# Reordering of the value-projection, landmark and next-batch prefetch steps, with the landmark similarity moved to other PSUM banks and the landmark sums moved to one engine

A Trainium2 kernel in raw Bass, reviewed for correctness before it was run.

## The reference

~~~python
import numpy as np
import jax
import jax.numpy as jnp
def _softmax(x, axis=-1):
    return jax.nn.softmax(x, axis=axis)
def _gelu(x):
    return jax.nn.gelu(x, approximate=True)
def _silu(x):
    return jax.nn.silu(x)
def _sigmoid(x):
    return jax.nn.sigmoid(x)
def _layernorm(x, axis=-1, eps=1e-05):
    m = jnp.mean(x, axis=axis, keepdims=True)
    v = jnp.var(x, axis=axis, keepdims=True)
    return (x - m) / jnp.sqrt(v + eps)
def _scatter_add(tgt, idx, src, axis=0):
    return tgt.at[idx].add(src)
def _segment_sum(src, seg, n):
    return jax.ops.segment_sum(src, seg, n)
kernel_name = 'mk_seq_postln_d1_jaxref_r2_00dda2'
def setup_inputs(seed: int=0):
    np.random.seed(seed)
    _w = jnp.asarray
    def _L0_attn_setup():
        import jax, jax.numpy as jnp
        import numpy as np
        HEADS = 16
        NUM_LANDMARKS = 64
        PINV_ITERS = 6
        D_MODEL = 512
        def _moore_penrose_pinv(x, num_iters):
            m = x.shape[-1]
            I = jnp.eye(m, dtype=x.dtype)
            V = x
            for _ in range(num_iters):
                KV = x @ V
                V = 0.25 * V @ (13.0 * I - KV @ (15.0 * I - KV @ (7.0 * I - KV)))
            return V
        key = jax.random.key(seed)
        k1, k2, k3 = jax.random.split(key, 3)
        b, n, d = (4, 2048, D_MODEL)
        hidden_states = jax.random.normal(k1, (b, n, d), dtype=jnp.float32)
        Wqkv = jax.random.normal(k2, (d, 3 * d), dtype=jnp.float32) * 0.02
        bqkv = jnp.zeros((3 * d,), dtype=jnp.float32)
        Wout = jax.random.normal(k3, (d, d), dtype=jnp.float32) * 0.02
        bout = jnp.zeros((d,), dtype=jnp.float32)
        return {'hidden_states': hidden_states, 'Wqkv': Wqkv, 'bqkv': bqkv, 'Wout': Wout, 'bout': bout}
    _L0_attn_in = _L0_attn_setup()
    def _L0_ffn_setup():
        import jax, jax.numpy as jnp
        import numpy as np
        INT8_MAX = 127.0
        def _absmax_scale(x, axes):
            amax = jnp.max(jnp.abs(x), axis=axes, keepdims=True)
            return jnp.maximum(amax, 1e-12) / INT8_MAX
        key = jax.random.key(seed)
        k1, k2 = jax.random.split(key)
        lhs = jax.random.normal(k1, (4, 4096, 512), dtype=jnp.float32)
        rhs = jax.random.normal(k2, (512, 512), dtype=jnp.float32)
        return {'lhs': lhs, 'rhs': rhs}
    _L0_ffn_in = _L0_ffn_setup()
    _d = {'L0_attn_hidden_states': _L0_attn_in['hidden_states'], 'L0_attn_Wqkv': _L0_attn_in['Wqkv'], 'L0_attn_bqkv': _L0_attn_in['bqkv'], 'L0_attn_Wout': _L0_attn_in['Wout'], 'L0_attn_bout': _L0_attn_in['bout'], 'L0_ffn_rhs': _L0_ffn_in['rhs']}
    _x0 = _d['L0_attn_hidden_states']
    _d['L0_attn_hidden_states'] = jax.random.normal(jax.random.fold_in(jax.random.key(seed), 1), (8, 2048, 512), dtype=_x0.dtype)
    del _x0
    return _d
def reference(L0_attn_hidden_states, L0_attn_Wqkv, L0_attn_bqkv, L0_attn_Wout, L0_attn_bout, L0_ffn_rhs):
    def _L0_attn_ref(hidden_states, Wqkv, bqkv, Wout, bout):
        import jax, jax.numpy as jnp
        import numpy as np
        HEADS = 16
        NUM_LANDMARKS = 64
        PINV_ITERS = 6
        D_MODEL = 512
        def _moore_penrose_pinv(x, num_iters):
            m = x.shape[-1]
            I = jnp.eye(m, dtype=x.dtype)
            V = x
            for _ in range(num_iters):
                KV = x @ V
                V = 0.25 * V @ (13.0 * I - KV @ (15.0 * I - KV @ (7.0 * I - KV)))
            return V
        b, n, d = hidden_states.shape
        h, m = (HEADS, NUM_LANDMARKS)
        dh = d // h
        scale = 1.0 / np.sqrt(dh).astype(np.float32)
        l = n // m
        qkv = hidden_states @ Wqkv + bqkv
        q, k, v = jnp.split(qkv, 3, axis=-1)
        def to_heads(t):
            return t.reshape(b, n, h, dh).transpose(0, 2, 1, 3)
        q, k, v = (to_heads(q), to_heads(k), to_heads(v))
        q = q * scale
        q_l = q.reshape(b, h, m, l, dh).mean(axis=3)
        k_l = k.reshape(b, h, m, l, dh).mean(axis=3)
        sim1 = jnp.einsum('bhid,bhjd->bhij', q, k_l)
        sim2 = jnp.einsum('bhid,bhjd->bhij', q_l, k_l)
        sim3 = jnp.einsum('bhid,bhjd->bhij', q_l, k)
        attn1 = jax.nn.softmax(sim1, axis=-1)
        attn2 = jax.nn.softmax(sim2, axis=-1)
        attn3 = jax.nn.softmax(sim3, axis=-1)
        attn2_inv = _moore_penrose_pinv(attn2, PINV_ITERS)
        out = attn1 @ (attn2_inv @ (attn3 @ v))
        out = out.transpose(0, 2, 1, 3).reshape(b, n, d)
        out = out @ Wout + bout
        return out
    def _L0_ffn_ref(lhs, rhs):
        import jax, jax.numpy as jnp
        import numpy as np
        INT8_MAX = 127.0
        def _absmax_scale(x, axes):
            amax = jnp.max(jnp.abs(x), axis=axes, keepdims=True)
            return jnp.maximum(amax, 1e-12) / INT8_MAX
        lhs_scale = _absmax_scale(lhs, (2,))
        rhs_scale = _absmax_scale(rhs, (0,))
        q_lhs = jnp.clip(jnp.round(lhs / lhs_scale), -INT8_MAX, INT8_MAX).astype(jnp.int8)
        q_rhs = jnp.clip(jnp.round(rhs / rhs_scale), -INT8_MAX, INT8_MAX).astype(jnp.int8)
        acc = jax.lax.dot_general(q_lhs, q_rhs, (((2,), (0,)), ((), ())), preferred_element_type=jnp.int32)
        return acc.astype(jnp.float32) * lhs_scale * rhs_scale
    x = L0_attn_hidden_states
    x = _layernorm(x + _L0_attn_ref(x, L0_attn_Wqkv, L0_attn_bqkv, L0_attn_Wout, L0_attn_bout), axis=-1)
    x = _layernorm(x + _L0_ffn_ref(x, L0_ffn_rhs), axis=-1)
    return x
_drawn_inputs = setup_inputs
def setup_inputs(seed=0):
    import zlib
    import numpy as np
    out = dict(_drawn_inputs(seed))
    spreads = {'L0_attn_bqkv': (0.0, 0.1), 'L0_attn_bout': (0.0, 0.278)}
    factors = {'L0_attn_Wqkv': 6.864}
    for name, (base, spread) in spreads.items():
        noise = np.random.default_rng([zlib.crc32(name.encode()), seed]).standard_normal(out[name].shape)
        drawn = base * np.exp(spread * noise) if base else spread * noise
        out[name] = jnp.asarray(drawn.astype(out[name].dtype))
    for name, factor in factors.items():
        out[name] = (out[name] * factor).astype(out[name].dtype)
    return out
~~~

## The kernel before

This version passed the check below.

Parts that the change does not touch are left out, as marked.

~~~python
from contextlib import ExitStack
import concourse.bass as bass
from concourse import mybir
F32 = mybir.dt.float32
F32R = mybir.dt.float32r
BF16 = mybir.dt.bfloat16
ALU = mybir.AluOpType
ACT = mybir.ActivationFunctionType
X = mybir.AxisListType.X
RMAX = bass.bass_isa.ReduceOp.max
P = 128
BATCH, N, D = 8, 2048, 512
HEADS, LM, DH = 16, 64, 32
ITERS = 6
KC = D // P
TILES = N // P
CH = 4
G = HEADS * DH // P
PAIRS = HEADS // 2
SEG = N // LM
SCALE = float(DH) ** -0.5
EPS = 1e-5
MAGIC = 1.5 * 2.0 ** 23
DUOS = N // 256
FIRST, SECOND, LAST = 0, 1, DUOS - 1
TURNS = DUOS - 3
PINV = ["KT"] + ["AT", "AN", "C", "E", "V"] * ITERS
PINV_ACT = [sum(w in ("KT", "AT", "V") for w in PINV[:k]) for k in range(len(PINV) + 1)]
AHEAD = 8
PINV_DVE = [k - a for k, a in enumerate(PINV_ACT)]
def phase1_steps():
    pinv = list(enumerate(PINV))
    def inverse():
        return [("PINV", *pinv.pop(0))] if pinv else []
    steps = []
    for c in range(1, CH):
        xt = [("XT", t) for t in range(max(4 * c, AHEAD), 4 * c + 4)]
        steps += xt[:-1] + [("K", 0, c - 1)] + xt[-1:]
    steps += [("V", 0, 0), ("LM",), ("K", 0, CH - 1), ("VT", 0, 0), ("LMT",)]
    steps += [("V", 0, 1), ("VT", 0, 1), ("SIM2",)]
    for c in range(CH):
        steps += [("S", 0, c), ("M", 0, c)]
    steps += [("V", 0, 2), ("MAX", 0)] + inverse() + [("EXP", 0, c) for c in range(CH)] + [("VT", 0, 2)]
    for p in range(PAIRS):
        g, more = p // 2, p + 1 < PAIRS
        yt = [("YT", p - 1)] if p else []
        sims = [[("S", p + 1, c), ("M", p + 1, c)] if more else [] for c in range(CH)]
        top = [("MAX", p + 1)] if more else []
        exps = [("EXP", p + 1, c) for c in range(CH)] if more else []
        if p % 2:
            if more:
                fill = [[("K", g + 1, c)] for c in range(CH)]
# ... lines 53 to 69 left out
STEPS = phase1_steps()
RING = [s for s in STEPS if s[0] in ("K", "V", "VT", "ET", "YT")]
WORK_BANK = {s: n % 2 for n, s in enumerate(RING)}
WORK_LAST = {s: RING[n - 2] if n >= 2 else None for n, s in enumerate(RING)}
DVE_BATCH, DVE_LOOP = 132, 12
POOL_BATCH, POOL_LOOP = 96, 12
CONSTANTS = 14
class Chain:
    def __init__(self, engine, sem, batch, per_batch):
        self.engine, self.sem, self.start = engine, sem, batch * per_batch
        self.n, self.loop = 0, 0
# ... lines 81 to 85 left out
    def __call__(self, instruction):
        self.n += 1
        instruction.then_inc(self.sem, 1)
        self.engine.wait_ge(self.sem, self.start + self.loop + self.n)
def build(nc, x_in, wqkv, bqkv, wout, bout, rhs, out):
    ctx = ExitStack()
    with ctx:
        def sb(name, shape, dt=F32, stack=ctx):
            return stack.enter_context(nc.sbuf_tensor(name, shape, dt))
        def ps(name, cols):
            return ctx.enter_context(nc.psum_tensor(name, [P, cols], F32))
        def sem(name):
            return ctx.enter_context(nc.semaphore(name))
        XH, XL = (sb(n, [P, KC, N], F32R) for n in ("XH", "XL"))
        WQH, WQL, WKH, WKL = (sb(n, [P, KC, D], F32R) for n in ("WQH", "WQL", "WKH", "WKL"))
        WSH, WSL = (sb(n, [P, KC, D], F32R) for n in ("WSH", "WSL"))
        QRHS = sb("QRHS", [P, KC, D], BF16)
        RSC = sb("RSC", [P, D])
        BOUT = sb("BOUT", [P, D])
        IDENT = sb("IDENT", [P, P])
        EYE = sb("EYE", [P, LM])
        BIAS = sb("BIAS", [P, 3 * G])
        KLH, KLL, QLH, QLL = (sb(n, [P, G, 256], F32R) for n in ("KLH", "KLL", "QLH", "QLL"))
        MX = sb("MX", [P, 2, HEADS])
        SM = sb("SM", [P, 2, HEADS])
        STAT = sb("STAT", [P, 4, 6])
        MV = sb("MV", [P, 4, 2])
        RSTD = sb("RSTD", [P, 4])
        NMR = sb("NMR", [P, 4])
        HALF = sb("HALF", [P, 1])
        EPSILON = sb("EPSILON", [P, 1])
        ZERO = sb("ZERO", [P, 1])
        TINY = sb("TINY", [P, 2])
        MAG = sb("MAG", [P, 2])
        SQ = sb("SQ", [P, 2])
        SQI = sb("SQI", [P, 2])
        AMAX = sb("AMAX", [P, 2])
        with ExitStack() as start:
            RAWW = sb("RAWW", [P, KC, 3 * D], F32, start)
            RAWO = sb("RAWO", [P, KC, D], F32, start)
            RAWR = sb("RAWR", [P, KC, D], F32, start)
            RAMAX = sb("RAMAX", [P, D], F32, start)
            RALL = sb("RALL", [P, D], F32, start)
            RINV = sb("RINV", [P, D], F32, start)
        with ExitStack() as phase1:
            KTH, KTL = (sb(n, [P, N], F32R, phase1) for n in ("KTH", "KTL"))
            VH, VL = (sb(n, [P, TILES, P], F32R, phase1) for n in ("VH", "VL"))
            E3 = sb("E3", [P, N], F32, phase1)
            VST = sb("VST", [P, D], F32, phase1)
            XS = sb("XS", [P, KC, LM], F32, phase1)
            XSB = sb("XSB", [P, KC, 2 * LM], F32R, phase1)
            LMS = sb("LMS", [P, 2 * G, LM], F32, phase1)
            YS = sb("YS", [P, P], F32, phase1)
            ETB = sb("ETB", [P, 2, 4, 2 * P], F32R, phase1)
            KN, VTI, ATI, T1, T2 = (sb(n, [P, PAIRS, LM], F32, phase1) for n in ("KN", "VTI", "ATI", "T1", "T2"))
            Y = sb("Y", [P, PAIRS, DH], F32, phase1)
            MC = sb("MC", [P, CH], F32, phase1)
# ... lines 143 to 148 left out
        with ExitStack() as phase2:
            MH, ML = (sb(n, [P, PAIRS, P], F32R, phase2) for n in ("MH", "ML"))
            QH, QL = (sb(n, [P, G, 256], F32R, phase2) for n in ("QH", "QL"))
            PR = sb("PR", [P, 2, HEADS * LM], F32, phase2)
            ATH, ATL = (sb(n, [P, PAIRS, 256], F32R, phase2) for n in ("ATH", "ATL"))
            OH, OL = (sb(n, [P, G, 256], F32R, phase2) for n in ("OH", "OL"))
            XR = sb("XR", [P, 2, D], F32, phase2)
            YB = sb("YB", [P, 2, D], F32, phase2)
            X1 = sb("X1", [P, 2, D], F32, phase2)
            ZB = sb("ZB", [P, 2, D], F32, phase2)
            QT = sb("QT", [P, 2, KC, P], BF16, phase2)
        SBANK = ps("SBANK", 2048)
        WORK = [ps("WORK0", 512), ps("WORK1", 512)]
        EB = [ps("EB0", 512), ps("EB1", 512)]
        AVB, PIB = EB
        wv_d = [nc.dram_tensor(f"wv_split{n}", [P, KC, D], F32).ap() for n in range(2)]
        wo_d = [nc.dram_tensor(f"wo_split{n}", [P, KC, D], F32).ap() for n in range(2)]
# ... lines 166 to 168 left out
        r_max, r_all, const_done, start_done = (sem(n) for n in ("r_max", "r_all", "const_done", "start_done"))
        x_loaded = [sem(f"x_loaded{s}") for s in range(4)]
        xr_loaded = [sem(f"xr_loaded{s}") for s in range(2)]
        stored = [sem(f"stored{s}") for s in range(2)]
        w_loaded = sem("w_loaded")
        xt_ready, xt_hi, xt_lo, xs_done, xs_hi, xs_lo = (sem(n) for n in (
            "xt_ready", "xt_hi", "xt_lo", "xs_done", "xs_hi", "xs_lo"))
        k_ready, k_hi, k_lo = (sem(n) for n in ("k_ready", "k_hi", "k_lo"))
        v_ready, v_out, vt_ready, vt_hi, vt_lo = (sem(n) for n in ("v_ready", "v_out", "vt_ready", "vt_hi", "vt_lo"))
        lm_ready, lm_copied, lmt_ready, lm_out, lm_sum, lm_hi, lm_lo = (sem(n) for n in (
            "lm_ready", "lm_copied", "lmt_ready", "lm_out", "lm_sum", "lm_hi", "lm_lo"))
        sim2_ready, sim2_sub, sim2_exp, kn_done = (sem(n) for n in ("sim2_ready", "sim2_sub", "sim2_exp", "kn_done"))
        pinv_ready, pinv_act, pinv_dve = (sem(n) for n in ("pinv_ready", "pinv_act", "pinv_dve"))
        s_ready, s_max, s_exp = (sem(n) for n in ("s_ready", "s_max", "s_exp"))
        et_ready, et_hi, et_lo = (sem(n) for n in ("et_ready", "et_hi", "et_lo"))
        av_ready, yc_act, yc_dve, yt_ready, y_done = (sem(n) for n in (
            "av_ready", "yc_act", "yc_dve", "yt_ready", "y_done"))
        m_ready, m_zero, m_hi, m_lo = (sem(n) for n in ("m_ready", "m_zero", "m_hi", "m_lo"))
        q_ready, q_hi, q_lo = (sem(n) for n in ("q_ready", "q_hi", "q_lo"))
        b_ready, b_sub, b_exp, b_sum, b_norm = (sem(n) for n in ("b_ready", "b_sub", "b_exp", "b_sum", "b_norm"))
# ... lines 189 to 196 left out
        def m_block(m, q, h):
            r = slice(64 * h, 64 * h + 64)
            at = 64 * q + 32 * h
            return (m[r].rearrange("p (g q) c -> p g q c", q=2)[:, :, q, at:at + DH],
                    PIB[r, 0:PAIRS * DH].rearrange("p (g q d) -> p g q d", g=G, q=2)[:, :, q, :])
        def spread(ap, rows, a, n):
            return ap.rearrange("p (a o) -> p a o", o=1).to_broadcast([rows, a, n])
        def settle_dve():
# ... lines 205 to 211 left out
        def _(sp):
            sp.dma_start(RAWW[:], wqkv.rearrange("(c p) n -> p c n", p=P)).then_inc(raw_in, 16)
            sp.dma_start(RAWO[:], wout.rearrange("(c p) n -> p c n", p=P)).then_inc(raw_in, 16)
            sp.dma_start(RAWR[:], rhs.rearrange("(c p) n -> p c n", p=P)).then_inc(raw_in, 16)
            sp.dma_start(BIAS[:], bqkv.rearrange("(t p) -> p t", p=P), allow_slow_non_contiguous=True).then_inc(raw_in, 16)
            sp.dma_start(BOUT[:], bout.rearrange("(a d) -> a d", a=1).to_broadcast([P, D])).then_inc(raw_in, 16)
            for n, (dram, count) in enumerate(((wo_d, 1), (wv_d, 4))):
# ... lines 219 to 224 left out
            def load_x(b, t, tile):
                if t >= 4:
                    sp.wait_ge(xt_ready, tile + (1 - 4))
                sp.dma_start(XR1[:, t % 4, :], x_t[bass.ds(tile, 1)].rearrange("a p d -> p (a d)")
                             ).then_inc(x_loaded[t % 4], 16)
            def batch(b, last):
                tiles_before = b * TILES if last else sp.snap(b * TILES)
                for t in range(AHEAD, TILES):
# ... lines 233 to 240 left out
                def load(i):
                    for s in range(2):
                        t = b * TILES + i * 2 + s
                        sp.wait_ge(y_read, b * TILES + (i * 2 + s - 1 if i is not FIRST else 0))
                        sp.dma_start(XR[:, s, :], x_t[bass.ds(t, 1)].rearrange("a p d -> p (a d)")
                                     ).then_inc(xr_loaded[s], 16)
# ... lines 247 to 350 left out
        def _(pe):
            def mm3(out_ap, lh, ll, rh, rl, start, stop):
                nc.tensor.matmul(out_ap, lh, rh, start=start, stop=False)
                nc.tensor.matmul(out_ap, lh, rl, start=False, stop=False)
# ... lines 355 to 366 left out
            def batch(b, last):
                def work(step_):
                    last = WORK_LAST[step_]
                    if last is not None:
                        kind, *at = last
                        if kind in ("K", "V", "VT"):
                            pe.wait_ge({"K": k_lo, "V": v_out, "VT": vt_lo}[kind], b * (G * CH) + at[0] * CH + at[1] + 1)
                        elif kind == "ET":
                            pe.wait_ge(et_lo, b * (PAIRS * CH) + at[0] * CH + at[1] + 1)
                        else:
                            pe.wait_ge(y_done, b * PAIRS + at[0] + 1)
                    return WORK[WORK_BANK[step_]]
                def queries(i, half):
                    if half == 0 and i is not FIRST:
                        pe.wait_ge(b_sub, b * TILES + i * 2 - 1)
# ... lines 382 to 399 left out
                for st in STEPS:
# ... lines 401 to 430 left out
                    elif kind == "LM":
                        pe.wait_ge(xs_lo, b + 1)
                        for q, (wh, wl) in enumerate(((WQH, WQL), (WKH, WKL))):
                            for kc in range(KC):
                                for w in (wh, wl):
                                    mm = nc.tensor.matmul(SBANK[:, q * 512:(q + 1) * 512], XSB[:, kc, :], w[:, kc, :],
                                                          start=kc == 0 and w is wh, stop=kc == KC - 1 and w is wl)
                        mm.then_inc(lm_ready, 1)
                    elif kind == "LMT":
                        pe.wait_ge(lm_copied, (b + 1) * 2)
                        for m in range(2 * G):
                            src = (T1, T2)[m // G][:].rearrange("p a m -> p (a m)")
                            mm = nc.tensor.transpose(SBANK[:, 1024 + m * P:1024 + (m + 1) * P],
                                                     src[:, (m % G) * P:(m % G + 1) * P], IDENT[:])
                        mm.then_inc(lmt_ready, 1)
                    elif kind == "SIM2":
                        pe.wait_ge(lm_lo, b * 8 + 8)
                        for p in range(PAIRS):
                            cols = slice((p % 2) * P, (p % 2) * P + P)
                            mm = mm3(SBANK[:, p * P:(p + 1) * P], QLH[:, p // 2, cols], QLL[:, p // 2, cols],
                                     KLH[:, p // 2, cols], KLL[:, p // 2, cols], True, True)
                        mm.then_inc(sim2_ready, 1)
                    elif kind == "S":
                        _, p, c = st
                        g = p // 2
                        pe.wait_ge(k_lo, b * (G * CH) + g * CH + c + 1)
                        if p == 0:
                            pe.wait_ge(sim2_sub, b + 1)
                        else:
                            pe.wait_ge(s_exp, b * (PAIRS * CH) + (p - 1) * CH + c + 1)
                        cols, toks = slice((p % 2) * P, (p % 2) * P + P), slice(c * 512, (c + 1) * 512)
                        mm3(SBANK[:, toks], QLH[:, g, cols], QLL[:, g, cols], KTH[:, toks], KTL[:, toks],
                            True, True).then_inc(s_ready, 1)
                    elif kind == "ET":
                        _, p, c = st
                        w = work(st)
                        pe.wait_ge(s_exp, b * (PAIRS * CH) + p * CH + c + 1)
                        for k in range(4):
# ... lines 469 to 520 left out
                def step(i, new, mid, old):
                    def turn(s):
                        w = WORK[s]
                        if mid:
# ... lines 525 to 562 left out
                            if s == 0:
                                pe.wait_ge(b_sub, b * TILES + i * 2 + 2)
                            pe.wait_ge(b_norm, b * TILES + i * 2 + s + 1)
                        for k in range(4):
                            p = 4 * half + k
                            mm = nc.tensor.transpose(w[:, k * P:(k + 1) * P], PR[:, s, p * P:(p + 1) * P], IDENT[:])
                        mm.then_inc(c_ready, 1)
                    if new and i is not FIRST:
                        sims(i, 0)
                    if old:
                        turn(0)
                    if new and i is not FIRST:
                        sims(i, 1)
                    if old:
                        turn(1)
                        ffn(0)
                    if mid:
                        attend(0)
                        attend(1)
                    if old:
                        ffn(1)
                    if new and i is not LAST:
                        queries(i + 1, 0)
                    if mid:
# ... lines 587 to 611 left out
        def _(act):
# ... lines 613 to 619 left out
            act.wait_ge(start_done, 1)
            def x_hi(b, t):
                act.wait_ge(xt_ready, b * TILES + t + 1)
                nc.scalar.copy(XH[:, :, t * P:(t + 1) * P],
                               SBANK[:, (t % 4) * 512:(t % 4 + 1) * 512].rearrange("p (c k) -> p c k", c=KC)
                               ).then_inc(xt_hi, 1)
            def batch(b, last):
                def queries(i, half):
                    act.wait_ge(q_ready, (b * DUOS + i) * 2 + half + 1)
                    if half == 0 and i is not FIRST:
                        act.wait_ge(b_ready, b * TILES + i * 2)
                    for k in range(2):
                        g = 2 * half + k
                        nc.scalar.activation(QH[:, g, :], SBANK[:, half * 512 + k * 256:half * 512 + (k + 1) * 256],
                                             ACT.Identity, bias=BIAS[:, g:g + 1]).then_inc(q_hi, 1)
                def exps(i, s):
                    act.wait_ge(b_sub, b * TILES + i * 2 + s + 1)
                    nc.scalar.activation(PR[:, s, :], PR[:, s, :], ACT.Exp, scale=SCALE).then_inc(b_exp, 1)
                for st in STEPS:
                    kind = st[0]
                    w = WORK[WORK_BANK[st]] if st in WORK_BANK else None
                    if kind == "XT":
                        t = st[1]
                        x_hi(b, t)
                        if t == TILES - 1:
                            act.wait_ge(xs_done, (b + 1) * TILES)
                            nc.scalar.copy(XSB[:, :, 0:LM], XS[:]).then_inc(xs_hi, 1)
                    elif kind == "K":
                        _, g, c = st
                        act.wait_ge(k_ready, b * (G * CH) + g * CH + c + 1)
                        nc.scalar.activation(KTH[:, c * 512:(c + 1) * 512], w[:], ACT.Identity,
                                             bias=BIAS[:, G + g:G + g + 1]).then_inc(k_hi, 1)
                    elif kind == "V":
                        _, g, c = st
# ... lines 654 to 656 left out
                        nc.scalar.activation(VST[:], w[:], ACT.Identity,
                                             bias=BIAS[:, 2 * G + g:2 * G + g + 1]).then_inc(v_out, 1)
                    elif kind == "VT":
                        _, g, c = st
                        act.wait_ge(vt_ready, b * (G * CH) + g * CH + c + 1)
                        nc.scalar.copy(VH[:, 4 * c:4 * c + 4, :], w[:].rearrange("p (k d) -> p k d", k=4)
                                       ).then_inc(vt_hi, 1)
                    elif kind == "LM":
                        for s in range(2):
                            act.wait_ge(stored[s], b * (16 * DUOS))
                        act.wait_ge(lm_ready, b + 1)
                        for q, dst in enumerate((T1, T2)):
                            nc.scalar.copy(dst[:], SBANK[:, q * 512:(q + 1) * 512].rearrange("p (a m) -> p a m", m=LM)
                                           ).then_inc(lm_copied, 1)
                    elif kind == "LMT":
                        act.wait_ge(lmt_ready, b + 1)
                        for m in range(2 * G):
                            nc.scalar.activation(LMS[:, m, :], SBANK[:, 1024 + m * P:1024 + m * P + LM], ACT.Identity,
                                                 bias=BIAS[:, m:m + 1], scale=1.0 / SEG).then_inc(lm_out, 1)
                        act.wait_ge(lm_sum, b + 1)
                        for q, hi in enumerate((QLH, KLH)):
                            for i in range(4):
                                r = slice(32 * i, 32 * i + 32)
                                nc.scalar.copy(hi[r, :, i * LM:(i + 1) * LM], LMS[r, q * G:(q + 1) * G, :]
                                               ).then_inc(lm_hi, 1)
                    elif kind == "SIM2":
                        act.wait_ge(sim2_sub, b + 1)
                        nc.scalar.activation(KN[:], KN[:], ACT.Exp, scale=SCALE).then_inc(sim2_exp, 1)
                    elif kind == "PINV" and st[2] in ("KT", "AT", "V"):
                        _, k, what = st
                        act.wait_ge(pinv_ready, b * len(PINV) + k + 1)
                        out_ = ATI if what == "AT" else VTI
                        nc.scalar.activation(out_[:], PIB[:].rearrange("p (q m) -> p q m", q=PAIRS), ACT.Identity,
                                             scale=0.25 if what == "V" else 1.0).then_inc(pinv_act, 1)
                    elif kind == "EXP":
                        _, p, c = st
# ... lines 693 to 723 left out
                def step(i, new, mid, old):
                    def quantised(s):
                        act.wait_ge(ft_ready, b * TILES + (i - 2) * 2 + s + 1)
                        act.wait_ge(f_ready, b * TILES + (i - 2) * 2)
                        nc.scalar.activation(QT[:, s, :, :], WORK[s][:].rearrange("p (c k) -> p c k", c=KC),
                                             ACT.Identity, bias=MAG[:, 1:2]).then_inc(qt_done, 1)
                    def attended(half):
                        act.wait_ge(d_ready, (b * DUOS + i - 1) * 2 + half + 1)
# ... lines 732 to 734 left out
                    def second_norm(s):
                        act.wait_ge(z_rstd, b * TILES + (i - 2) * 2 + s + 1)
                        nc.scalar.activation(ZB[:, s, :], ZB[:, s, :], ACT.Identity, bias=NMR[:, 2 + s:3 + s],
                                             scale=RSTD[:, 2 + s:3 + s]).then_inc(o_done, 1)
                    def store(s):
                        t = b * TILES + (i - 2) * 2 + s
# ... lines 741 to 743 left out
                    def first_norm(s):
# ... lines 745 to 748 left out
                        nc.scalar.activation(X1[:, s, :], YB[:, s, :], ACT.Identity, bias=NMR[:, s:s + 1],
                                             scale=RSTD[:, s:s + 1]).then_inc(x1_done, 1)
                    def rounded(s):
                        act.wait_ge(q_scale, b * TILES + (i - 1) * 2 + s + 1)
                        nc.scalar.activation(YB[:, s, :], X1[:, s, :], ACT.Identity, bias=MAG[:, 0:1],
                                             scale=SQI[:, s:s + 1]).then_inc(u_done, 1)
                    def turned(s, half):
                        w = WORK[half][:] if s else SBANK[:, (2 + half) * 512:(3 + half) * 512]
# ... lines 757 to 771 left out
                    if old and not mid and not last:
                        x_hi(b + 1, 4)
                        x_hi(b + 1, 5)
                    if old:
                        second_norm(0)
                        second_norm(1)
                    if old and not mid and not last:
                        x_hi(b + 1, 6)
                        x_hi(b + 1, 7)
                    if mid:
                        first_norm(0)
                    if old:
                        store(0)
                        store(1)
                    if mid:
                        first_norm(1)
                        rounded(0)
                    if new and i is not LAST:
                        queries(i + 1, 1)
                    if new:
                        turned(0, 0)
                        turned(0, 1)
                    if mid:
                        rounded(1)
                    if new:
                        turned(1, 0)
                        turned(1, 1)
                    elif mid and not last:
                        for t in range(4):
                            x_hi(b + 1, t)
                step(FIRST, True, False, False)
                step(SECOND, True, True, False)
                with act.Fori(0, TURNS) as j:
                    step(j + 2, True, True, True)
                step(LAST, True, True, True)
                step(DUOS, False, True, True)
                step(DUOS + 1, False, False, True)
            for t in range(AHEAD):
                x_hi(0, t)
# ... lines 811 to 814 left out
        def _(dve):
# ... lines 816 to 819 left out
            for n, (lo, hi, raw) in enumerate(((WSL, WSH, RAWO[:]), (WQL, WQH, RAWW[:, :, 0:D]),
                                               (WKL, WKH, RAWW[:, :, D:2 * D]), (WSL, WSH, RAWW[:, :, 2 * D:3 * D]))):
                dve.wait_ge(w_hi, n + 1)
                nc.vector.tensor_tensor(lo[:], raw, hi[:].bitcast(F32), sub).then_inc(w_lo, 1)
            first = Chain(dve, rhs_own, 0, 0)
            dve.wait_ge(r_all, 1)
# ... lines 826 to 829 left out
            first(nc.vector.tensor_scalar(RAWR[:], RAWR[:], MAGIC, None, ALU.add))
            nc.vector.tensor_scalar(QRHS[:], RAWR[:], -MAGIC, None, ALU.add).then_inc(start_done, 1)
            dve.wait_ge(const_done, CONSTANTS)
            dve.wait_ge(w_kept, 64)
            dve.wait_ge(start_done, 1)
            def x_lo(b, t):
                w = SBANK[:, (t % 4) * 512:(t % 4 + 1) * 512]
                dve.wait_ge(xt_hi, b * TILES + t + 1)
                nc.vector.tensor_tensor(XL[:, :, t * P:(t + 1) * P], w.rearrange("p (c k) -> p c k", c=KC),
                                        XH[:, :, t * P:(t + 1) * P].bitcast(F32), sub).then_inc(xt_lo, 1)
                nc.vector.tensor_reduce(XS[:, :, t * 4:(t + 1) * 4],
                                        w.rearrange("p (c s j) -> p c s j", c=KC, j=SEG), X, ALU.add
                                        ).then_inc(xs_done, 1)
            def batch(b, last):
                link = Chain(dve, dve_own, b, DVE_BATCH)
                def queries(i, half):
                    dve.wait_ge(q_hi, (b * DUOS + i) * 4 + 2 * half + 2)
                    for k in range(2):
# ... lines 848 to 851 left out
                def shift(i, s):
# ... lines 853 to 858 left out
                    nc.vector.tensor_tensor(PR[:, s, :].rearrange("p (h m) -> p h m", m=LM), sims,
                                            spread(MX[:, s, :], P, HEADS, LM), sub).then_inc(b_sub, 1)
                for st in STEPS:
                    kind = st[0]
# ... lines 863 to 871 left out
                    elif kind == "K":
                        _, g, c = st
                        toks = slice(c * 512, (c + 1) * 512)
                        dve.wait_ge(k_hi, b * (G * CH) + g * CH + c + 1)
                        nc.vector.scalar_tensor_tensor(KTL[:, toks], w[:], BIAS[:, G + g:G + g + 1],
                                                       KTH[:, toks].bitcast(F32), ALU.add, sub).then_inc(k_lo, 1)
                    elif kind == "VT":
                        _, g, c = st
                        dve.wait_ge(vt_hi, b * (G * CH) + g * CH + c + 1)
                        nc.vector.tensor_tensor(VL[:, 4 * c:4 * c + 4, :], w[:].rearrange("p (k d) -> p k d", k=4),
                                                VH[:, 4 * c:4 * c + 4, :].bitcast(F32), sub).then_inc(vt_lo, 1)
                    elif kind == "LMT":
                        dve.wait_ge(lm_out, (b + 1) * (2 * G))
                        nc.vector.scalar_tensor_tensor(LMS[:], SBANK[:, 1024:2048].rearrange("p (m k) -> p m k", k=P)[:, :, LM:P],
                                                       1.0 / SEG, LMS[:], ALU.mult, ALU.add).then_inc(lm_sum, 1)
                        for q, (lo, hi) in enumerate(((QLL, QLH), (KLL, KLH))):
                            for i in range(4):
                                r = slice(32 * i, 32 * i + 32)
                                dve.wait_ge(lm_hi, b * 8 + 4 * q + i + 1)
                                nc.vector.tensor_tensor(lo[r, :, i * LM:(i + 1) * LM], LMS[r, q * G:(q + 1) * G, :],
                                                        hi[r, :, i * LM:(i + 1) * LM].bitcast(F32), sub
                                                        ).then_inc(lm_lo, 1)
                    elif kind == "SIM2":
                        for s in range(2):
                            dve.wait_ge(stored[s], b * (16 * DUOS))
                        dve.wait_ge(sim2_ready, b + 1)
                        blocks = [(slice(64 * h, 64 * h + 64),
                                   SBANK[64 * h:64 * h + 64, 0:PAIRS * P].rearrange("p (q m) -> p q m", q=PAIRS)
                                   [:, :, 64 * h:64 * h + 64]) for h in range(2)]
                        for r, sims2 in blocks:
                            link(nc.vector.tensor_reduce(MX2[r, :], sims2, X, ALU.max))
                        for r, sims2 in blocks:
                            ins = nc.vector.tensor_tensor(KN[r], sims2, spread(MX2[r, :], 64, PAIRS, LM), sub)
                        ins.then_inc(sim2_sub, 1)
                        dve.wait_ge(sim2_exp, b + 1)
                        link(nc.vector.tensor_reduce(SM2[:], KN[:], X, ALU.add))
                        link(nc.vector.reciprocal(SM2[:], SM2[:]))
                        nc.vector.tensor_tensor(KN[:], KN[:], spread(SM2[:], P, PAIRS, LM), ALU.mult).then_inc(kn_done, 1)
                    elif kind == "PINV" and st[2] in ("AN", "C", "E"):
                        _, k, what = st
                        dve.wait_ge(pinv_ready, b * len(PINV) + k + 1)
                        out_, times = {"AN": (T1, 7.0), "C": (T2, 15.0), "E": (T1, 13.0)}[what]
                        nc.vector.scalar_tensor_tensor(out_[:], EYE[:].rearrange("p (a m) -> p a m", a=1).to_broadcast([P, PAIRS, LM]),
                                                       times, PIB[:].rearrange("p (q m) -> p q m", q=PAIRS),
                                                       ALU.mult, sub).then_inc(pinv_dve, 1)
                    elif kind == "M":
                        _, p, c = st
# ... lines 919 to 927 left out
                    elif kind == "ET":
                        _, p, c = st
                        dve.wait_ge(et_hi, b * (PAIRS * CH) + p * CH + c + 1)
                        nc.vector.tensor_tensor(ETB[:, c % 2, :, P:2 * P], w[:].rearrange("p (k m) -> p k m", k=4),
                                                ETB[:, c % 2, :, 0:P].bitcast(F32), sub).then_inc(et_lo, 1)
                    elif kind == "YC":
                        p = st[1]
                        dve.wait_ge(yc_act, b * PAIRS + p + 1)
                        nc.vector.tensor_tensor(YS[:], YS[:], AVB[:, P:2 * P], ALU.add).then_inc(yc_dve, 1)
                    elif kind == "YT":
                        p = st[1]
# ... lines 939 to 942 left out
                        for h in range(2):
                            r, at = slice(64 * h, 64 * h + 64), 64 * (p % 2) + 32 * h
                            ins = nc.vector.tensor_scalar(Y[r, p, :], w[r, at:at + DH], R3S[r, p:p + 1], None, ALU.mult)
                        ins.then_inc(y_done, 1)
                    elif kind == "Q":
                        queries(FIRST, st[1])
                    elif kind == "SIM1":
                        shift(FIRST, st[1])
                    elif kind == "MFIN":
                        for q in range(2):
                            for h in range(2):
                                dve.wait_ge(m_hi, b * 4 + 4)
                                dst, src = m_block(ML, q, h)
                                ins = nc.vector.tensor_tensor(dst, src, m_block(MH, q, h)[0].bitcast(F32), sub)
                        ins.then_inc(m_lo, 1)
                def step(i, new, mid, old):
                    def sums(s):
                        dve.wait_ge(b_exp, b * TILES + i * 2 + s + 1)
                        link(nc.vector.tensor_reduce(SM[:, s, :], PR[:, s, :].rearrange("p (h m) -> p h m", m=LM),
# ... lines 962 to 969 left out
                    def scaled(s):
# ... lines 971 to 974 left out
                        nc.vector.scalar_tensor_tensor(ZB[:, s, :], EB[s][:], SQ[:, s:s + 1], RSC[:],
                                                       ALU.mult, ALU.mult).then_inc(z_read, 1)
                    def second_stats(s):
                        dve.wait_ge(z_sum, b * TILES + (i - 2) * 2 + s + 1)
# ... lines 979 to 981 left out
                    def first_stats(s):
# ... lines 983 to 985 left out
                        if i is not SECOND:
                            dve.wait_ge(ft_ready, t - 1)
                        nc.vector.tensor_tensor(YB[:, s, :], EB[s][:], XR[:, s, :], ALU.add).then_inc(y_read, 1)
                        dve.wait_ge(y_read, t + 1)
                        link(nc.vector.bn_stats(STAT[:, s, :], YB[:, s, :]))
# ... lines 991 to 999 left out
                    def turned(s, half):
# ... lines 1001 to 1003 left out
                        nc.vector.tensor_tensor(ATL[:, at[0], at[1]], w.rearrange("p (k m) -> p k m", k=4),
                                                ATH[:, at[0], at[1]].bitcast(F32), sub).then_inc(c_lo, 1)
                    if new and i is not FIRST:
                        shift(i, 0)
# ... lines 1008 to 1021 left out
                    if old and not mid and not last:
                        x_lo(b + 1, 4)
                        x_lo(b + 1, 5)
                    if old:
                        second_stats(0)
                        second_stats(1)
                    if old and not mid and not last:
                        x_lo(b + 1, 6)
                        x_lo(b + 1, 7)
                    if mid:
                        first_stats(0)
                        first_stats(1)
                        scales(0)
                        scales(1)
                    if new:
                        if i is not LAST:
                            queries(i + 1, 1)
                        for s in range(2):
                            for half in range(2):
                                turned(s, half)
                    elif mid and not last:
                        for t in range(4):
                            x_lo(b + 1, t)
                step(FIRST, True, False, False)
                step(SECOND, True, True, False)
                link.enter(DVE_LOOP)
                with dve.Fori(0, TURNS) as j:
                    link.loop = j * DVE_LOOP
                    step(j + 2, True, True, True)
                link.leave(TURNS)
                step(LAST, True, True, True)
# ... lines 1053 to 1060 left out
_INS = ["L0_attn_hidden_states", "L0_attn_Wqkv", "L0_attn_bqkv", "L0_attn_Wout", "L0_attn_bout", "L0_ffn_rhs"]
def kernel(**inputs):
# ... lines 1063 to 1068 left out
    for name in _INS:
        a = _np.ascontiguousarray(inputs[name])
        arrays[f"in_{name}_dram"] = a
        args.append(nc.dram_tensor(f"in_{name}_dram", a.shape, _mybir.dt.from_np(a.dtype), kind="ExternalInput").ap())
    args.append(nc.dram_tensor("out_0_dram", (BATCH, N, D), F32, kind="ExternalOutput").ap())
# ... lines 1074 to 1077 left out
~~~

## The change

The change shortens the serial stretch around the landmark computation and fills gaps at batch and duo boundaries. The landmark similarity goes to the two idle EB banks, so the first pair's scores can start in SBANK without waiting for it. Both halves of the landmark mean and the bias are summed on the Vector engine, which removes eight small ScalarE activations and a semaphore. Value-projection chunks run earlier, and the query evacuations and next-batch tile splits are spread between the normalisation steps.

~~~diff
--- before.py
+++ after.py
@@ -35,13 +35,13 @@
     steps = []
     for c in range(1, CH):
         xt = [("XT", t) for t in range(max(4 * c, AHEAD), 4 * c + 4)]
         steps += xt[:-1] + [("K", 0, c - 1)] + xt[-1:]
-    steps += [("V", 0, 0), ("LM",), ("K", 0, CH - 1), ("VT", 0, 0), ("LMT",)]
-    steps += [("V", 0, 1), ("VT", 0, 1), ("SIM2",)]
+    steps += [("V", 0, 0), ("LM",), ("K", 0, CH - 1), ("LMT",), ("VT", 0, 0)]
+    steps += [("V", 0, 1), ("VT", 0, 1), ("V", 0, 2), ("SIM2",), ("VT", 0, 2)]
     for c in range(CH):
         steps += [("S", 0, c), ("M", 0, c)]
-    steps += [("V", 0, 2), ("MAX", 0)] + inverse() + [("EXP", 0, c) for c in range(CH)] + [("VT", 0, 2)]
+    steps += [("V", 0, 3), ("MAX", 0)] + inverse() + [("EXP", 0, c) for c in range(CH)] + [("VT", 0, 3)]
     for p in range(PAIRS):
         g, more = p // 2, p + 1 < PAIRS
         yt = [("YT", p - 1)] if p else []
         sims = [[("S", p + 1, c), ("M", p + 1, c)] if more else [] for c in range(CH)]
@@ -174,10 +174,10 @@
         xt_ready, xt_hi, xt_lo, xs_done, xs_hi, xs_lo = (sem(n) for n in (
             "xt_ready", "xt_hi", "xt_lo", "xs_done", "xs_hi", "xs_lo"))
         k_ready, k_hi, k_lo = (sem(n) for n in ("k_ready", "k_hi", "k_lo"))
         v_ready, v_out, vt_ready, vt_hi, vt_lo = (sem(n) for n in ("v_ready", "v_out", "vt_ready", "vt_hi", "vt_lo"))
-        lm_ready, lm_copied, lmt_ready, lm_out, lm_sum, lm_hi, lm_lo = (sem(n) for n in (
-            "lm_ready", "lm_copied", "lmt_ready", "lm_out", "lm_sum", "lm_hi", "lm_lo"))
+        lm_ready, lm_copied, lmt_ready, lm_sum, lm_hi, lm_lo = (sem(n) for n in (
+            "lm_ready", "lm_copied", "lmt_ready", "lm_sum", "lm_hi", "lm_lo"))
         sim2_ready, sim2_sub, sim2_exp, kn_done = (sem(n) for n in ("sim2_ready", "sim2_sub", "sim2_exp", "kn_done"))
         pinv_ready, pinv_act, pinv_dve = (sem(n) for n in ("pinv_ready", "pinv_act", "pinv_dve"))
         s_ready, s_max, s_exp = (sem(n) for n in ("s_ready", "s_max", "s_exp"))
         et_ready, et_hi, et_lo = (sem(n) for n in ("et_ready", "et_hi", "et_lo"))
@@ -446,18 +446,16 @@
                     elif kind == "SIM2":
                         pe.wait_ge(lm_lo, b * 8 + 8)
                         for p in range(PAIRS):
                             cols = slice((p % 2) * P, (p % 2) * P + P)
-                            mm = mm3(SBANK[:, p * P:(p + 1) * P], QLH[:, p // 2, cols], QLL[:, p // 2, cols],
+                            mm = mm3(EB[p // 4][:, (p % 4) * P:(p % 4 + 1) * P], QLH[:, p // 2, cols], QLL[:, p // 2, cols],
                                      KLH[:, p // 2, cols], KLL[:, p // 2, cols], True, True)
                         mm.then_inc(sim2_ready, 1)
                     elif kind == "S":
                         _, p, c = st
                         g = p // 2
                         pe.wait_ge(k_lo, b * (G * CH) + g * CH + c + 1)
-                        if p == 0:
-                            pe.wait_ge(sim2_sub, b + 1)
-                        else:
+                        if p:
                             pe.wait_ge(s_exp, b * (PAIRS * CH) + (p - 1) * CH + c + 1)
                         cols, toks = slice((p % 2) * P, (p % 2) * P + P), slice(c * 512, (c + 1) * 512)
                         mm3(SBANK[:, toks], QLH[:, g, cols], QLL[:, g, cols], KTH[:, toks], KTL[:, toks],
                             True, True).then_inc(s_ready, 1)
@@ -568,13 +566,12 @@
                             mm = nc.tensor.transpose(w[:, k * P:(k + 1) * P], PR[:, s, p * P:(p + 1) * P], IDENT[:])
                         mm.then_inc(c_ready, 1)
                     if new and i is not FIRST:
                         sims(i, 0)
-                    if old:
-                        turn(0)
                     if new and i is not FIRST:
                         sims(i, 1)
                     if old:
+                        turn(0)
                         turn(1)
                         ffn(0)
                     if mid:
                         attend(0)
@@ -668,12 +665,8 @@
                         for q, dst in enumerate((T1, T2)):
                             nc.scalar.copy(dst[:], SBANK[:, q * 512:(q + 1) * 512].rearrange("p (a m) -> p a m", m=LM)
                                            ).then_inc(lm_copied, 1)
                     elif kind == "LMT":
-                        act.wait_ge(lmt_ready, b + 1)
-                        for m in range(2 * G):
-                            nc.scalar.activation(LMS[:, m, :], SBANK[:, 1024 + m * P:1024 + m * P + LM], ACT.Identity,
-                                                 bias=BIAS[:, m:m + 1], scale=1.0 / SEG).then_inc(lm_out, 1)
                         act.wait_ge(lm_sum, b + 1)
                         for q, hi in enumerate((QLH, KLH)):
                             for i in range(4):
                                 r = slice(32 * i, 32 * i + 32)
@@ -777,29 +770,34 @@
                         second_norm(1)
                     if old and not mid and not last:
                         x_hi(b + 1, 6)
                         x_hi(b + 1, 7)
+                    ahead = mid and not new and not last
                     if mid:
                         first_norm(0)
+                    if ahead:
+                        x_hi(b + 1, 0)
+                    if new and i is not LAST:
+                        queries(i + 1, 1)
                     if old:
                         store(0)
                         store(1)
                     if mid:
                         first_norm(1)
                         rounded(0)
-                    if new and i is not LAST:
-                        queries(i + 1, 1)
+                    if ahead:
+                        x_hi(b + 1, 1)
                     if new:
                         turned(0, 0)
                         turned(0, 1)
                     if mid:
                         rounded(1)
                     if new:
                         turned(1, 0)
                         turned(1, 1)
-                    elif mid and not last:
-                        for t in range(4):
-                            x_hi(b + 1, t)
+                    if ahead:
+                        x_hi(b + 1, 2)
+                        x_hi(b + 1, 3)
                 step(FIRST, True, False, False)
                 step(SECOND, True, True, False)
                 with act.Fori(0, TURNS) as j:
                     step(j + 2, True, True, True)
@@ -880,11 +878,14 @@
                         dve.wait_ge(vt_hi, b * (G * CH) + g * CH + c + 1)
                         nc.vector.tensor_tensor(VL[:, 4 * c:4 * c + 4, :], w[:].rearrange("p (k d) -> p k d", k=4),
                                                 VH[:, 4 * c:4 * c + 4, :].bitcast(F32), sub).then_inc(vt_lo, 1)
                     elif kind == "LMT":
-                        dve.wait_ge(lm_out, (b + 1) * (2 * G))
-                        nc.vector.scalar_tensor_tensor(LMS[:], SBANK[:, 1024:2048].rearrange("p (m k) -> p m k", k=P)[:, :, LM:P],
-                                                       1.0 / SEG, LMS[:], ALU.mult, ALU.add).then_inc(lm_sum, 1)
+                        dve.wait_ge(lmt_ready, b + 1)
+                        sums = SBANK[:, 1024:2048].rearrange("p (m k) -> p m k", k=P)
+                        link(nc.vector.scalar_tensor_tensor(LMS[:], sums[:, :, 0:LM], 1.0 / SEG,
+                                                            spread(BIAS[:, 0:2 * G], P, 2 * G, LM), ALU.mult, ALU.add))
+                        nc.vector.scalar_tensor_tensor(LMS[:], sums[:, :, LM:P], 1.0 / SEG, LMS[:], ALU.mult, ALU.add
+                                                       ).then_inc(lm_sum, 1)
                         for q, (lo, hi) in enumerate(((QLL, QLH), (KLL, KLH))):
                             for i in range(4):
                                 r = slice(32 * i, 32 * i + 32)
                                 dve.wait_ge(lm_hi, b * 8 + 4 * q + i + 1)
@@ -894,15 +895,16 @@
                     elif kind == "SIM2":
                         for s in range(2):
                             dve.wait_ge(stored[s], b * (16 * DUOS))
                         dve.wait_ge(sim2_ready, b + 1)
-                        blocks = [(slice(64 * h, 64 * h + 64),
-                                   SBANK[64 * h:64 * h + 64, 0:PAIRS * P].rearrange("p (q m) -> p q m", q=PAIRS)
-                                   [:, :, 64 * h:64 * h + 64]) for h in range(2)]
-                        for r, sims2 in blocks:
-                            link(nc.vector.tensor_reduce(MX2[r, :], sims2, X, ALU.max))
-                        for r, sims2 in blocks:
-                            ins = nc.vector.tensor_tensor(KN[r], sims2, spread(MX2[r, :], 64, PAIRS, LM), sub)
+                        blocks = [(slice(64 * h, 64 * h + 64), slice(4 * k, 4 * k + 4),
+                                   EB[k][64 * h:64 * h + 64, :].rearrange("p (q m) -> p q m", q=4)[:, :, 64 * h:64 * h + 64])
+                                  for k in range(2) for h in range(2)]
+                        for r, pairs, sims2 in blocks:
+                            top = nc.vector.tensor_reduce(MX2[r, pairs], sims2, X, ALU.max)
+                        link(top)
+                        for r, pairs, sims2 in blocks:
+                            ins = nc.vector.tensor_tensor(KN[r, pairs, :], sims2, spread(MX2[r, pairs], 64, 4, LM), sub)
                         ins.then_inc(sim2_sub, 1)
                         dve.wait_ge(sim2_exp, b + 1)
                         link(nc.vector.tensor_reduce(SM2[:], KN[:], X, ALU.add))
                         link(nc.vector.reciprocal(SM2[:], SM2[:]))
@@ -1027,21 +1029,26 @@
                         second_stats(1)
                     if old and not mid and not last:
                         x_lo(b + 1, 6)
                         x_lo(b + 1, 7)
+                    ahead = mid and not new and not last
                     if mid:
                         first_stats(0)
                         first_stats(1)
+                    if ahead:
+                        x_lo(b + 1, 0)
+                    if mid:
                         scales(0)
+                    if new and i is not LAST:
+                        queries(i + 1, 1)
+                    if mid:
                         scales(1)
                     if new:
-                        if i is not LAST:
-                            queries(i + 1, 1)
                         for s in range(2):
                             for half in range(2):
                                 turned(s, half)
-                    elif mid and not last:
-                        for t in range(4):
+                    if ahead:
+                        for t in range(1, 4):
                             x_lo(b + 1, t)
                 step(FIRST, True, False, False)
                 step(SECOND, True, True, False)
                 link.enter(DVE_LOOP)
~~~

## The check

The check is the build for the chip, then a run in the instruction-level simulator with its race detector on. The run must end, and the outputs must be finite and agree with the reference within bounds. The ways it can end:

A. it passes
B. a data race: two accesses to the same memory (SBUF, PSUM or DRAM) that nothing orders, a PSUM bank conflict among them
C. a semaphore race: a wait that different increments can meet, or an increment or clear that is not ordered with a wait and can change what the wait sees
D. deadlock or hang: instructions wait on each other for ever, whether the build finds the cycle, the simulator stops, or the run times out
E. NaN or inf turns up in an output or on the way
F. wrong values: finite, but they differ from the reference by more than the check allows
G. a read of memory that was never written or still holds another tile's data, or an access out of bounds
H. the build refuses the kernel: no space, an operand or instruction that the hardware rules do not allow, or a check of the builder such as low-precision accumulation
I. the chip stops the program with an error

## The review, before the run

**EB banks under SIM2 (new writer).** PE now writes `EB[p // 4]`, which earlier held the previous batch's phase 2 results.
- PE first passes `pe.wait_ge(lm_lo, b * 8 + 8)`. DVE raises `lm_lo` after its last `z_read` of the previous batch, and only after `lm_hi` from ACT. Readers on both engines are therefore behind it.
- After SIM2, DVE reads EB up to `sim2_sub`. PINV "KT" needs normalised KN, and `kn_done` follows `sim2_sub`. ET and AV of pair 0 follow `s_exp`, which ACT raises after its own `sim2_sub` wait.
- Eight pairs of 128 columns fill two 512-column banks exactly. Each accumulation group closes before the next `start` in its bank.

**Dropped `sim2_sub` wait before S(0, c).** The scores overwrite all of SBANK. Banks 0 and 1 were last read by the `lm_copied` copies, which PE awaited at LMT. Banks 2 and 3 were last read by DVE's two LMT sums, which precede `lm_lo`. S(0, 0) follows SIM2 on PE, so it is covered.

**LMS.** DVE is now the first writer.
- By the allocation sizes, LMS (45–47 KiB into the shared region) lies over OL.
- DVE waits `lmt_ready`; PE had waited `lm_copied`; ACT had waited `stored`. All three are closed transitively.
- The second sum reads LMS after the first, and `link(` waits between them. ACT's copies still wait `lm_sum`.
- Each sum has one PSUM input. `spread(BIAS[:, 0:2 * G], P, 2 * G, LM)` gives [128, 8, 64], matching the output, with the same per-block bias as before.

**Chain count.** `DVE_BATCH` stays 132. LMT adds one `link`, and SIM2's maximum goes from two to one. The four reductions share the wait on the last one. Multi-instruction groups with one increment already passed before (KN, Y, MFIN), so in-order DVE completion is accepted. The loop's 12 links are untouched.

**WORK ring.** The start becomes K00 K01 K02 V00 K03 VT00 V01 VT01 V02 VT02 V03 VT03. V02 waits `v_out` 2, VT02 waits `vt_lo` 2, V03 waits `v_out` 3, and VT03 waits `vt_lo` 3. Each producer is earlier in every engine's order. The single VST buffer also works: V03 needs VT02 read, and PE does VT02 before V03.

**Step DUOS.**
- ACT now runs first_norm(0), x_hi 0, stores, first_norm(1), rounded(0), x_hi 1, rounded(1), x_hi 2 and 3. DVE runs both first_stats, x_lo 0, both scales, x_lo 1–3.
- x_lo 0 needs x_hi 0, which needs first_norm(0) and thus first_stats(0). rounded(0) needs scales(0), which needs x_lo 0. There is no cycle if PE's next-batch transposes follow only the projections.
- XS (42–43 KiB) overlies OH. Both first_stats read the projection result, so PE has finished reading OH before x_lo 0 writes.

**Loop queries.** ACT's `queries(i + 1, 1)` precedes first_norm(1), and DVE's precedes scales(1). Neither PE's queries nor ACT's copies depend on those. QH reuse is still guarded by the `b_ready` wait in half 0. On PE, `turn(0)` after `sims(i, 1)` only delays WORK[0]; the scores use SBANK.

**Numerics.** Only the order of one bias addition changes.

**Least trusted.** V(0, 3) is now in the prologue, but the code that emitted it earlier is in the elided pair loop, which the change does not touch. The loop must skip steps already listed. A fixed emission would duplicate it and, unless the elided lines refuse that, give 17 `v_ready` increments per batch against waits that count 16. The deliberate move of both V and VT suggests the skip exists. Second is the unseen place of PE's next-batch transposes: if they waited on `rounded`, the new order would hang.

Chances: A 0.78, B 0.06, C 0.03, D 0.06, E 0.01, F 0.03, G 0.01, H 0.02, I 0.00.

Forecast: A.

## The result

The version passed the check.

## Which parts matter

Each of these was run through the same check:

- the change without its part at lines 39 to 179 (from `steps += [("V", 0, 0), ("LM",), ("K", 0, CH - 1), ("VT", 0, 0), ("LMT"`) of the kernel before: passed the check

## Why

**SIM2 in the EB banks.**
- PE writes pair p to `EB[p // 4]`, columns `(p % 4) * P`. DVE reads `EB[k]` with `slice(4 * k, 4 * k + 4)`, so the indices match, and 4 x 128 = 512 columns fill one bank.
- The old contents are done with. PE first passes `pe.wait_ge(lm_lo, b * 8 + 8)`, and DVE raises `lm_lo` behind its last EB read of the previous batch. The `lm_hi` waits place ACT's earlier work before it too.
- Dropping `pe.wait_ge(sim2_sub, b + 1)` before S(0, c) is sound only because SIM2 left SBANK. Had SIM2 stayed at `SBANK[:, p * P:(p + 1) * P]`, S(0, 0) could overwrite scores that DVE was still reducing (not run).
- The earlier SBANK readers are closed. PE passed `lm_copied` for banks 0 and 1. Both DVE sums over banks 2 and 3 precede `lm_lo`.

**Landmark sums on DVE.**
- The second sum reads LMS, which the first wrote; `link(` puts a wait between them.
- `BIAS[:, 0:2 * G]` holds eight columns, q blocks then k blocks, the order of `m` in LMT.
- The formula is unchanged: first half / 32 plus bias, then second half / 32. SEG is 2048 / 64 = 32, so the scale is a power of two.
- Each instruction has one PSUM input. Fusing both halves into one instruction would be wrong on the chip: the Trainium skill's PSUM page says a second PSUM tensor input is read as zeros.

**Chain count.** LMT gains one `link`, and SIM2's maximum goes from two to one, so `DVE_BATCH` stays at 132. With 131 calls, `assert link.n == DVE_BATCH` would stop the trace; without it, the first wait of the second batch would ask for 133 with only 132 posted, a hang. With 133 calls, the same assert would stop the trace; without it, later batches' waits could be met early, by one more increment in each batch. Neither was run.

**End of batch, step DUOS.**
- ACT order: first_norm(0), x_hi 0, first_norm(1), rounded(0), x_hi 1, rounded(1), x_hi 2 and 3. DVE order: first_stats(0), first_stats(1), x_lo 0, scales(0), scales(1), x_lo 1 to 3.
- Only x_lo 0 stands before scales(0), and only x_hi 0 stands before rounded(0). If x_lo 1 also stood before scales(0), DVE would wait there for `xt_hi` of tile 1. ACT raises that after rounded(0), and rounded(0) waits for `q_scale`. By its name `q_scale` comes from scales(0), which would be behind the stuck x_lo 1: a cycle (not run).
- By the declared sizes, XS at 42 to 43 KiB of the shared region lies over `OH[:, 2, :]`. Tile 0 writes floats 0–3, 64–67, 128–131 and 192–195 there, touching the columns of both tiles of the duo. Placing x_lo 0 after both first_stats, which read the projection out of EB, keeps PE's OH reads ahead of it.

**Queries in the loop.** ACT's `queries(i + 1, 1)` precedes first_norm(1), and DVE's follows scales(0) and precedes scales(1). Had ACT's been put after rounded(1), with DVE's before scales(1), each engine would have waited for the other (not run).

**Step order.** The ring's start becomes K, K, K, V, K, VT, V, VT, V, VT, V, VT, and each entry from the third on waits on the one two places back, which all engines meet earlier. The run that kept the old step order passed, and so did the whole change. V(0, 3) is in the prologue list only in the new order, and the pair loop's text is the same in both, so that loop presumably skips what is already listed.

**Not settled.** The other parts were not run apart. PE's place for the next batch's transposes, `scales`, and several waits are left out; that they fit follows only from the pass.

## On a chip

The pass says nothing of the time saved, which is the point of the reordering. On a chip, the single wait after the fourth SIM2 maximum covers the three before it if the Vector engine finishes its instructions in order; the Trainium skill's PSUM page states that its queue is strict FIFO. No run on a chip is shown.

## The review in hindsight

The forecast was right. What decided it was tracing each removed wait to another one: `lm_lo` and `lm_copied` for SBANK and EB, `lmt_ready` for LMS, and the two orders in step DUOS checked against each other for a cycle. The note that XS lies over OH and that both first_stats precede x_lo 0 was the finest of these.

One statement is wrong, though harmless: "Only the order of one bias addition changes." The old ScalarE activation already computed the first half times `1.0 / SEG` plus the bias, and the Vector engine then added the second half. The new code adds in the same order; only the engine of the first step differs.

The place it trusted least, V(0, 3) possibly listed twice, was a fair doubt about lines left out. The pass of both step orders answers it.

## What to carry to other kernels

When a wait is deleted, list every earlier reader and writer of the bytes (in PSUM, of the banks) that the instructions behind it read or overwrite and find what still orders each; here moving SIM2 to other banks is what made the deletion sound. When work is interleaved on two engines, write both orders side by side: check that a consumer moved ahead of a step does not wait for a producer that stands behind something that step feeds. Recount chained semaphores whose per-batch total is a constant, and check overlaid SBUF buffers by their sizes when a write moves earlier.
